# A change to a kernel

A Trainium2 kernel in raw Bass. Each change is traced through the code before it is run; then its result is given, and at the end why.

## The inputs

The reference program's inputs, by name, type and shape:

~~~text
L0_attn_x: float32 [2, 1024, 128]
L0_attn_Wq: float32 [128, 128]
L0_attn_bq: float32 [128]
L0_attn_Wk: float32 [128, 128]
L0_attn_bk: float32 [128]
L0_attn_Wv: float32 [128, 128]
L0_attn_bv: float32 [128]
L0_ffn_router_w: float32 [8, 128]
L0_ffn_w1: float32 [8, 128, 512]
L0_ffn_b1: float32 [8, 512]
L0_ffn_w2: float32 [8, 512, 128]
L0_ffn_b2: float32 [8, 128]
L0_c: float32 [2, 128]
L0_wmod: float32 [128, 768]
L1_attn_Wq: float32 [128, 1024]
L1_attn_Wk: float32 [128, 1024]
L1_attn_Wv: float32 [128, 1024]
L1_attn_Wo: float32 [1024, 128]
L1_attn_rel_emb: float32 [32, 16]
L1_ffn_wi: float32 [512, 128]
L1_ffn_bi: float32 [512]
L1_ffn_wo: float32 [128, 512]
L1_ffn_bo: float32 [128]
L1_ffn_lora_A: float32 [8, 16, 128]
L1_ffn_lora_B: float32 [8, 512, 16]
L1_ffn_gate_w: float32 [8, 128]
L1_ffn_gate_b: float32 [8]
L1_c: float32 [2, 128]
L1_wmod: float32 [128, 768]
~~~

## The kernel

This version passes the check below. Parts that the changes do not touch are left out, as marked.

~~~python
from contextlib import ExitStack
import numpy as np
import concourse.bass as bass
from concourse import mybir
F32 = mybir.dt.float32
F32R = mybir.dt.float32r
BF16 = mybir.dt.bfloat16
U32 = mybir.dt.uint32
ALU = mybir.AluOpType
ACT = mybir.ActivationFunctionType
AX = mybir.AxisListType
P = 128
B, S, D = 2, 1024, 128
TB = S // P
NT = B * TB
E = 8
F = 512
FC = F // P
N = B * S
CAP = -(-3 * N // (2 * E))
CT = CAP // P
H, DK = 16, 64
PAIRS = H // 2
R = 16
BUCKETS = 32
EPS = 1e-5
QK_SCALE = float(D) ** -0.5
NEG = -3.0e38
VEC = 2048
STRIP = S + (TB - 1) * P
CK = 512
UNITS = PAIRS * B
TILES = UNITS * TB
GROUPS = TILES // 2
FILLS = TILES // 4
RING = 3
ROWS = 64
def rel_one_hot():
    hot = np.zeros((BUCKETS, VEC), np.float32)
    for col in range(VEC - 1):
        rel = col - (S - 1)
        n = abs(rel)
        if n < 8:
# ... lines 44 to 50 stand in the diff
          L1_attn_Wq, L1_attn_Wk, L1_attn_Wv, L1_attn_Wo, L1_attn_rel_emb,
          L1_ffn_wi, L1_ffn_bi, L1_ffn_wo, L1_ffn_bo, L1_ffn_lora_A, L1_ffn_lora_B,
          L1_ffn_gate_w, L1_ffn_gate_b, L1_c, L1_wmod, out):
    with ExitStack() as ctx:
        ctx.enter_context(nc.allow_non_contiguous_dma(reason="small weight rearrangements"))
        def sb(name, shape, dt=F32):
            return ctx.enter_context(nc.sbuf_tensor(name, shape, dt))
        def ps(name, cols):
            return ctx.enter_context(nc.psum_tensor(name, [P, cols], F32))
        slots_in = nc.dram_tensor("slots_in", (E * CAP + N, D), F32, kind="Internal").ap()
        slots_out = nc.dram_tensor("slots_out", (E * CAP, D), F32, kind="Internal").ap()
        bias_vec = nc.dram_tensor("bias_vec", (H, VEC), F32, kind="Internal")
        x = sb("x", [P, NT, D])
        h_high = sb("h_high", [P, N], F32R)
        h_low = sb("h_low", [P, N], F32R)
        h_parts = (h_high, h_low)
        with nc.sbuf_tensor("arena", [P, 8 * N], F32) as arena:
            pass
        soft = sb("soft", [P, RING, 2, S])
        PTs = sb("PTs", [P, 2, 2, TB, 2 * P])
        ctxs = sb("ctxs", [P, 4, 2 * P])
        w_parts = sb("w_parts", [P, 2, 2, CK], F32R)
        hT = sb("hT", [P, N])
        ident = sb("ident", [P, P])
        mod = sb("mod", [P, 2, B, 4, D])
        modc = sb("modc", [P, 2, 4, B])
        bst = sb("bst", [P, NT, 6])
# ... lines 78 to 96 stand in the diff
        iota8 = st[:, 1, 0:E]
        def part(region, at, n):
            return region[:, at:at + n]
# ... lines 100 to 105 left out
        before = part(arena, 15876, 64).bitcast(BF16)
# ... lines 107 to 112 left out
        flat = strips[:, :, :, :].rearrange("p a h n -> p (a h n)")
        q0T, k0T = part(flat, 0, N), part(flat, N, N)
        v0 = part(flat, 2 * N, N).rearrange("p (t d) -> p t d", t=NT)
# ... lines 116 to 123 left out
        lowrank = [part(h_high, 0, 512), part(h_high, 512, 512)]
        masked = h_low[:, :].rearrange("p (j a n) -> p j a n", j=2, a=2)
        passes = ((0, 0), (1, 0), (0, 1))
        hot_wide = part(flat, 0, 8 * P).rearrange("p (j t d) -> p j t d", j=2, t=4)
        h = probs[:, :, :].rearrange("p a (t d) -> p (a t) d", d=D)
        tmp = probsT[:, :, :, :, :].rearrange("p a h k q -> p (a h k) q")
        tmp1, tmp2 = tmp[:, 0:NT, :], tmp[:, NT:2 * NT, :]
        gates = mod[:, :, :, 0:4:3, :].rearrange("p l b m d -> p (l b) m d")
# ... lines 132 to 137 left out
        rows = V1[0:ROWS, 1, 0, :]
        vec_sb = arena[0:H, 8192:8192 + VEC]
        hot_sb = arena[32:32 + BUCKETS, 8192:8192 + VEC]
# ... lines 141 to 151 stand in the diff
            if name not in sems:
                sems[name] = ctx.enter_context(nc.semaphore("s_" + name))
            return sems[name]
        C_B1, C_BQ, C_BK, C_BI, C_C, C_RW, C_GW, NROWS = 0, 32, 33, 34, 38, 42, 50, 58
        WI, LA, WO, LB = 0, 4, 5, 9
        def bc_rows(ap, n):
# ... lines 158 to 163 stand in the diff
        def out_of(f):
            mine = [g for g in range(f + 1) if (fills0[g][0] == "v") == (fills0[f][0] == "v")]
            return ("v0_out" if fills0[f][0] == "v" else "qk0_out"), len(mine)
        def load_strips(sp, p):
            sp.dma_start(strips[:, p % 2, :, :],
# ... lines 169 to 190 stand in the diff
            kind, q = chunks[c]
            act.wait_ge(ev("proj_full"), 6 * u + c + 1)
            if kind == "v":
                if u >= 2:
# ... lines 195 to 204 stand in the diff
                return
            k = 0 if kind == "q" else 2
            dve.wait_ge(ev("high_out"), 6 * u + c + 1)
            dve.scalar_tensor_tensor(out=qk[u % 2][:, k + 1, q * CK:(q + 1) * CK], in0=chunk_bank(u, c),
# ... lines 209 to 243 stand in the diff
            if i == 0:
                pe.wait_ge(ev("low_out"), 4 * u + 4)
# ... lines 246 to 249 left out
            for k in range(2):
                for m, (qp, kp) in enumerate(((0, 2), (0, 3), (1, 2))):
                    for hd in range(2):
                        mine = slice(hd * DK, hd * DK + DK)
                        ins = pe.matmul(SC[hd][:, k * CK:(k + 1) * CK], qk[u % 2][mine, qp, i * P:(i + 1) * P],
                                        qk[u % 2][mine, kp, k * CK:(k + 1) * CK], start=(m == 0), stop=(m == 2))
# ... lines 256 to 301 stand in the diff
        def pe_slot(pe, n):
            if n + 2 < TILES:
                pe_scores(pe, n + 2)
            if 0 <= n < TILES:
                pe_turn(pe, n, 0)
# ... lines 307 to 341 stand in the diff
            elif what == "turn":
# ... lines 343 to 353 stand in the diff
            dve.wait_ge(ev("scores"), m + 1)
# ... lines 355 to 392 stand in the diff
            sp.dma_start(rows[C_B1:C_B1 + 32, :], L0_ffn_b1.rearrange("e (c f) -> (e c) f", c=FC)).then_inc(ev("ld_rows"), 16)
            sp.dma_start(rows[C_BQ:C_BQ + 1, :], L0_attn_bq.unsqueeze(0)).then_inc(ev("ld_rows"), 16)
# ... lines 395 to 400 left out
            for b in range(B):
# ... lines 402 to 405 left out
            sp.dma_start(bvb, L0_attn_bv.unsqueeze(0).to_broadcast([P, D])).then_inc(ev("ld_bv"), 16)
# ... lines 407 to 411 left out
            sp.dma_start(b2b, L0_ffn_b2.unsqueeze(0).to_broadcast([P, E, D])).then_inc(ev("ld_b2"), 16)
# ... lines 413 to 424 left out
            for half in range(2):
                at = half * E * CT // 2
                sp.dma_start(slot_rows[:, at:at + E * CT // 2, :],
                             slots_in[at * P:(at + E * CT // 2) * P, :].rearrange("(t p) d -> p t d", p=P)).then_inc(ev("slots_loaded%d" % half), 16)
            for e in range(E):
                sp.wait_ge(ev("expert_out"), e + 1)
# ... lines 431 to 437 stand in the diff
                    load_strips(sp, p + 1)
            sp.dma_start(raw[:, WI:WI + FC, :], L1_ffn_wi.rearrange("(c p) d -> p c d", p=P)).then_inc(ev("ld_ffn"), 16)
# ... lines 440 to 444 left out
            sp.dma_start(bob, L1_ffn_bo.unsqueeze(0).to_broadcast([P, D])).then_inc(ev("ld_ffn"), 16)
# ... lines 446 to 454 left out
        def _(pool):
            steps = [0]
            def link(ins):
                steps[0] += 1
                ins.then_inc(ev("pool_step"), 1)
                pool.wait_ge(ev("pool_step"), steps[0])
# ... lines 461 to 480 left out
            for b in range(B):
                pool.tensor_tensor(wog[:, b, :, :], woall[:, :, :], bc_tiles(mod[:, 1, b, 0, :], PAIRS), ALU.mult).then_inc(ev("wog_ready"), 1)
            for b in range(B):
                pool.wait_ge(ev("h_ready"), 4 + 2 * b + 2)
                link(pool.tensor_tensor(tmp2[:, tiles(b), :], h[:, tiles(b), :], bc_tiles(mod[:, 0, b, 2, :], TB), ALU.mult))
                link(pool.tensor_tensor(tmp2[:, tiles(b), :], tmp2[:, tiles(b), :], bc_tiles(mod[:, 0, b, 1, :], TB), ALU.add))
            pool.wait_ge(ev("slots_zeroed"), 16)
            pool.wait_ge(ev("slot_numbers"), 1)
# ... lines 489 to 520 stand in the diff
                link(pool.tensor_copy(w_parts[:, w, 0, :], full))
                pool.tensor_tensor(w_parts[:, w, 1, :], full, w_parts[:, w, 0, :].bitcast(F32),
                                   ALU.subtract).then_inc(ev("ffn_w_split"), 1)
            for k in range(4):
                pool.wait_ge(ev("hT_ready"), 12 + k + 1)
                at = slice(k * 512, (k + 1) * 512)
                link(pool.tensor_copy(h_ffn[0][:, at], hT[:, at]))
                pool.tensor_tensor(h_ffn[1][:, at], hT[:, at], h_ffn[0][:, at].bitcast(F32),
                                   ALU.subtract).then_inc(ev("ffn_h_split"), 1)
        @block.scalar
        def _(act):
            act.wait_ge(ev("rows_turned"), 1)
            act.copy(cols[:, 0:NROWS], MI[:, 0:NROWS]).then_inc(ev("cols_ready"), 1)
            act.wait_ge(ev("cols_ready"), 1)
            act.activation(siluT, cols[:, C_C:C_C + 4], ACT.Exp, scale=-1.0).then_inc(ev("silu_exp"), 1)
            act.wait_ge(ev("w0_turned"), 1)
            act.copy(w0T.rearrange("p w d -> p (w d)"), SC[0][:, 0:384]).then_inc(ev("w0T_ready"), 1)
            def norm_roots(n, batches=(0, 1)):
                for b in batches:
                    act.wait_ge(ev("var_ready"), 2 * n + b + 1)
                    act.activation(st[:, 3, tiles(b)], st[:, 2, tiles(b)], ACT.Sqrt).then_inc(ev("root_ready"), 1)
            def norm_out(n, batches=(0, 1)):
                layer, m = n // 2, 2 * (n % 2)
                if n == 0:
# ... lines 545 to 556 stand in the diff
                act.copy(mod[:, k // 2, k % 2, :, :].rearrange("p m d -> p (m d)"), four_sc[k]).then_inc(ev("mod_copied"), 1)
            norm_out(0)
            for k in range(4):
                act.wait_ge(ev("vec_full"), k + 1)
                act.mul(vec_sb[:, k * 512:(k + 1) * 512], four[k][0:H, :], -1.0).then_inc(ev("vec_ready"), 1)
            act.wait_ge(ev("gates_ready"), 1)
            n_qk = 0
            for f, (kind, b, half) in enumerate(fills0):
                if kind == "v":
                    continue
                act.wait_ge(ev("proj0_full"), f + 1)
                dst, col = (q0T, C_BQ) if kind == "q" else (k0T, C_BK)
                act.activation(dst[:, b * S + half * 512:b * S + half * 512 + 512], four[f % 4], ACT.Identity,
                               bias=cols[:, col:col + 1]).then_inc(ev("qk0_out"), 1)
                n_qk += 1
            for i in range(NT + 2):
                if i < NT:
                    w = (i % TB + 1) * P
                    act.wait_ge(ev("nmax0"), i + 1)
# ... lines 576 to 582 stand in the diff
                    act.wait_ge(ev("pt0A_full"), j + 1)
                    if j >= 4:
                        act.wait_ge(ev("pv0"), j - 3)
                    act.copy(tmp[:, (j % 4) * TB:(j % 4) * TB + m, :].rearrange("p k q -> p (k q)"),
                             PT[0][:, 0:m * P]).then_inc(ev("pt0A_out"), 1)
            for b in range(B):
                norm_roots(1, (b,))
# ... lines 590 to 592 left out
            for k in range(0, 6, 2):
                act.wait_ge(ev("slots_turned"), k + 1)
                act.copy(slotT[:, k * 512:(k + 1) * 512], four[k % 4]).then_inc(ev("slotT_act"), 1)
            for e in range(E):
                for c in range(FC):
# ... lines 598 to 600 left out
                    act.activation(gelu[:, e % 2, c, 0:CAP], four_sc[c][:, 0:CAP], ACT.Gelu,
                                   bias=cols[:, e * FC + c:e * FC + c + 1]).then_inc(ev("gelu_out"), 1)
            norm_roots(2, (0,))
            norm_out(2, (0,))
            for c in range(6):
                act_chunk(act, 0, c)
# ... lines 607 to 615 stand in the diff
            act.wait_ge(ev("logits_shifted"), 2)
            act.activation(rt[:, 1, :, :], rt[:, 0, :, :], ACT.Exp).then_inc(ev("router_exp"), 1)
            for k in range(4):
# ... lines 619 to 621 left out
                act.copy(lowrank[0], MI[:, :]).then_inc(ev("low_ready"), 1)
                for j in range(2):
                    for c in range(FC):
# ... lines 625 to 628 left out
                        act.activation(act_r[:, j, c, :], four_sc[n % 4], ACT.Relu,
                                       bias=cols[:, C_BI + c:C_BI + c + 1]).then_inc(ev("relu_out"), 1)
        @block.vector
        def _(dve):
            steps = [0]
            def link(ins):
                steps[0] += 1
                ins.then_inc(ev("dve_step"), 1)
                dve.wait_ge(ev("dve_step"), steps[0])
            tt, ts, red = dve.tensor_tensor, dve.tensor_scalar, dve.tensor_reduce
            dve.wait_ge(ev("silu_exp"), 1)
            link(ts(siluT, siluT, 1.0, None, ALU.add))
            link(dve.reciprocal(siluT, siluT))
            tt(siluT, siluT, cols[:, C_C:C_C + 4], ALU.mult).then_inc(ev("silu_ready"), 1)
            def norm_variance(n, b):
# ... lines 644 to 646 left out
                ts(st[:, 2, tiles(b)], mv[:, tiles(b), 1], EPS, None, ALU.add).then_inc(ev("var_ready"), 1)
            def norm_stats(n, batches=(0, 1)):
                for b in batches:
# ... lines 650 to 656 stand in the diff
                    norm_variance(n, b)
            def norm_rows(n, batches=(0, 1)):
                for b in batches:
# ... lines 660 to 662 left out
                    link(dve.reciprocal(st[:, 4, tiles(b)], root))
                    link(tt(st[:, 4, tiles(b)], st[:, 4, tiles(b)], var, ALU.mult))
                    link(tt(st[:, 4, tiles(b)], st[:, 4, tiles(b)], root, ALU.add))
                    link(ts(st[:, 4, tiles(b)], st[:, 4, tiles(b)], 0.5, None, ALU.mult))
                    link(dve.reciprocal(st[:, 5, tiles(b)], st[:, 4, tiles(b)]))
                    for t in range(b * TB, b * TB + TB):
                        ins = ts(h[:, t, :], x[:, t, :], mv[:, t, 0:1], st[:, 5, t:t + 1], ALU.subtract, ALU.mult)
# ... lines 670 to 674 left out
            view = MI[:, 64:64 + 16].rearrange("p (l m b) -> p l m b", l=2, m=4)
            dve.tensor_copy(modc[:, :, 0:4:2, :], view[:, :, 0:4:2, :]).then_inc(ev("modc_ready"), 1)
            ts(modc[:, :, 1:4:2, :], view[:, :, 1:4:2, :], 1.0, None, ALU.add).then_inc(ev("modc_ready"), 1)
# ... lines 678 to 684 left out
            ts(mod[:, 0, :, 2, :], mod[:, 0, :, 2, :], 1.0, None, ALU.add).then_inc(ev("gates_ready"), 1)
            dve.wait_ge(ev("gates_ready"), 1)
            dve.wait_ge(ev("ld_bv"), 16)
            for f, (kind, b, half) in enumerate(fills0):
# ... lines 689 to 691 left out
                t0 = b * TB + 4 * half
                tt(v0[:, t0:t0 + 4, :], four[f % 4].rearrange("p (t d) -> p t d", d=D), bc_tiles(bvb, 4),
                   ALU.add).then_inc(ev("v0_out"), 1)
            dve.wait_ge(ev("consts"), 8)
            for i in range(NT + 4):
                if i < NT:
                    w = (i % TB + 1) * P
                    dve.wait_ge(ev("scores0"), i + 1)
                    link(tt(SC[i % 2][:, w - P:w], SC[i % 2][:, w - P:w], causal, ALU.add))
                    link(red(st[:, 6, i:i + 1], SC[i % 2][:, 0:w], AX.X, ALU.max))
                    ts(nmax[:, i % 4:i % 4 + 1], st[:, 6, i:i + 1], -QK_SCALE, None, ALU.mult).then_inc(ev("nmax0"), 1)
                if 2 <= i < NT + 2:
# ... lines 704 to 706 left out
                    if m > 0:
                        if j >= 4:
                            dve.wait_ge(ev("pv0"), j - 3)
                        dve.tensor_copy(tmp[:, (j % 4) * TB + 4:(j % 4) * TB + 4 + m, :].rearrange("p k q -> p (k q)"),
                                        PT[1][:, 0:m * P]).then_inc(ev("pt0B_out"), 1)
# ... lines 712 to 720 stand in the diff
                    dve.wait_ge(ev("att0_out"), j + 1)
                if i == TB + 4:
# ... lines 723 to 726 left out
            def router_probs(n):
                lg = MI[:, 0:NT * E].rearrange("p (t e) -> p t e", e=E)
                dve.wait_ge(ev("logits_full"), n + 1)
                if n == 1:
                    dve.wait_ge(ev("ld_ffn"), 16 * 9)
                    link(tt(rt[:, 0, :, :], lg, bc_tiles(gbb, NT), ALU.add))
# ... lines 733 to 735 left out
                tt(rt[:, 0, :, :], rt[:, 0, :, :], bc_rows(st[:, 7, :], E), ALU.subtract).then_inc(ev("logits_shifted"), 1)
                dve.wait_ge(ev("router_exp"), n + 1)
                link(red(st[:, 6, :], rt[:, 1, :, :], AX.X, ALU.add))
                link(dve.reciprocal(st[:, 6, :], st[:, 6, :]))
# ... lines 740 to 761 left out
            tt(slot_g, st[:, 4, :], st[:, 5, :], ALU.add).then_inc(ev("slot_numbers"), 1)
            for k in range(1, 6, 2):
                dve.wait_ge(ev("slots_turned"), k + 1)
                dve.tensor_copy(slotT[:, k * 512:(k + 1) * 512], four[k % 4]).then_inc(ev("slotT_dve"), 1)
            dve.wait_ge(ev("ld_b2"), 16)
            for e in range(E):
                dve.wait_ge(ev("expert_full"), e + 1)
                tt(slot_rows[:, e * CT:(e + 1) * CT, :], PT[e % 2][:, 0:CAP].rearrange("p (t d) -> p t d", d=D),
                   bc_tiles(b2b[:, e, :], CT), ALU.add).then_inc(ev("expert_out"), 1)
            for b in range(B):
                for q in (2 * b, 2 * b + 1):
                    quarter = slice(4 * q, 4 * q + 4)
                    dve.wait_ge(ev("gathered%d" % q), 16 * 4)
                    for t in range(4 * q, 4 * q + 4):
                        ins = dve.scalar_tensor_tensor(out=tmp1[:, t, :], in0=tmp1[:, t, :], scalar=st[:, 7, t:t + 1],
                                                       in1=mod[:, 0, b, 3, :], op0=ALU.mult, op1=ALU.mult)
                    link(ins)
                    ins = tt(x[:, quarter, :], x[:, quarter, :], tmp1[:, quarter, :], ALU.add)
# ... lines 780 to 787 left out
            for c in range(3):
                dve_chunk(dve, 0, c)
# ... lines 790 to 796 stand in the diff
                    norm_rows(3, (0,))
            norm_stats(3, (1,))
# ... lines 799 to 801 left out
            link(dve.scalar_tensor_tensor(out=rt[:, 0, :, :], in0=rt[:, 2, :, :], scalar=-2.0, in1=rt[:, 0, :, :],
                                          op0=ALU.mult, op1=ALU.add))
            first_max(st[:, 5, :], rt[:, 3, :, :])
            link(tt(rt[:, 3, :, :], rt[:, 3, :, :], rt[:, 2, :, :], ALU.subtract))
            ts(st[:, 4, :], st[:, 5, :], 1.0, None, ALU.mult).then_inc(ev("hot2_ready"), 1)
            dve.wait_ge(ev("hot2_ready"), 1)
            link(tt(st[:, 7, :], st[:, 7, :], st[:, 5, :], ALU.add))
            def write_out(k):
                dve.wait_ge(ev("y_full"), k + 1)
                y = h[:, 4 * k:4 * k + 4, :]
                dve.scalar_tensor_tensor(out=y, in0=bc_tiles(bob, 4), scalar=2.0,
                                         in1=CX[:, :].rearrange("p (t d) -> p t d", d=D), op0=ALU.mult, op1=ALU.add).then_inc(ev("y_out"), 1)
# ... lines 814 to 818 left out
                tt(x[:, 4 * k:4 * k + 4, :], x[:, 4 * k:4 * k + 4, :], y, ALU.add).then_inc(ev("y_ready"), 1)
# ... lines 820 to 824 left out
            for k in range(4):
                dve.wait_ge(ev("low_ready"), k + 1)
                tt(lowrank[1], MI[:, :], lowrank[0].bitcast(F32), ALU.subtract).then_inc(ev("low_split"), 1)
                dve.wait_ge(ev("low_split"), k + 1)
                for j in range(2):
# ... lines 830 to 833 left out
                    tt(masked[:, j, 1, :], PT[j][:, :], lowrank[1].bitcast(F32), ALU.mult).then_inc(ev("masked"), 1)
# ... lines 835 to 838 left out
                for c in range(FC):
                    dve.wait_ge(ev("relu_out"), 8 * k + FC + c + 1)
                    tt(act_r[:, 0, c, :], act_r[:, 0, c, :], act_r[:, 1, c, :], ALU.add).then_inc(ev("hidden_sum"), 1)
            write_out(3)
        @block.tensor
        def _(pe):
# ... lines 845 to 850 left out
            pe.transpose(MI[:, 0:NROWS], rows[0:NROWS, :], ident[0:NROWS, 0:NROWS]).then_inc(ev("rows_turned"), 1)
# ... lines 852 to 864 left out
            for layer in range(2):
                for n, m in enumerate((0, 1, 3, 4)):
                    at = 64 + layer * 8 + n * 2
# ... lines 868 to 883 left out
            for k in range(4):
                mm(four[k][0:H, :], rel_sb, hot_sb[:, k * 512:(k + 1) * 512], start=True, stop=True).then_inc(ev("vec_full"), 1)
            pe.wait_ge(ev("vec_ready"), 4)
            for f, (kind, b, half) in enumerate(fills0):
# ... lines 888 to 890 left out
                pe.wait_ge(ev("hT_ready"), 2 * b + half + 1)
                at = b * S + half * 512
# ... lines 893 to 901 left out
            for i in range(NT + 3):
                if i < NT:
                    b, w = i // TB, (i % TB + 1) * P
                    if i >= 2:
                        pe.wait_ge(ev("exp0"), i - 1)
# ... lines 907 to 911 left out
                if 2 <= i < NT + 2:
                    j = i - 2
                    pe.wait_ge(ev("exp0"), j + 1)
# ... lines 915 to 958 left out
            ins = mm(MI[:, P:2 * P], before, hot1b[:, 1:, :].rearrange("p t e -> p (t e)"), start=False, stop=True,
                     skip_group_check=True)
# ... lines 961 to 977 left out
            for e in range(E + 1):
# ... lines 979 to 984 left out
                if e >= 1:
# ... lines 986 to 989 left out
                    for t in range(CT):
                        for c in range(FC):
                            ins = mm(PT[d % 2][:, t * P:(t + 1) * P], gelu[:, d % 2, c, t * P:(t + 1) * P], w2[:, d, c, :],
# ... lines 993 to 996 left out
            keep_clock(four_sc[3], 24)
            norm(2, (0,))
            pe.wait_ge(ev("h_split"), 2)
# ... lines 1000 to 1002 left out
            pe.wait_ge(ev("h_split"), 4)
            pe.wait_ge(ev("wog_ready"), 2)
            for n in range(-2, TILES + 3):
# ... lines 1006 to 1012 stand in the diff
                for c in range(FC):
                    if k >= 1:
                        pe.wait_ge(ev("relu_out"), 8 * k - 3 + c)
                    for n, (wp, hp) in enumerate(passes):
                        mm(four_sc[c], w_parts[:, 0, wp, c * P:(c + 1) * P], h_ffn[hp][:, k * 512:(k + 1) * 512],
                           start=(n == 0), stop=False, skip_group_check=True)
# ... lines 1019 to 1021 left out
            def choices(k):
                if k >= 1:
                    pe.wait_ge(ev("low_split"), k)
                mm(MI[:, :], wT[:, LA, :], hT[:, k * 512:(k + 1) * 512], start=True, stop=True).then_inc(ev("low_full"), 1)
                for j in range(2):
                    if k == 0 and j == 0:
                        keep_clock(CX, 10)
# ... lines 1029 to 1077 left out
~~~

## The check

Each version is built for the chip and then run in the instruction-level simulator with its race detector on. The run must end, and the outputs must be finite and agree with the reference within bounds. A version can fail by a data race, a semaphore race, a deadlock, NaN or inf, wrong values, a read of memory that it has not written, or a refusal by the build. The simulator fills memory that was never written with NaN and refuses most reads of bytes that still belong to an earlier tile. The race detector takes semaphore waits and drains, with what follows from them, as order. Queue order serves between TensorE's matmuls and transposes, except in the row-tile case below; on another engine it does not order a compute instruction's write after an earlier compute instruction's read, whatever the distance. It also counts as data races, when nothing orders them, two engines on one PSUM bank and 32-partition quadrant, reads included; two matmuls from different row tiles of one tiling mode into one bank and quadrant; and two Pool instructions in which different Q7 cores both read or both write the same 16 partitions, the cores being counted from each operand's start partition. A wait on an engine's compute instruction covers its earlier compute instructions. Most reads of SBUF or PSUM bytes last written under another tensor's name are refused, padding included.

## Change 1, to the kernel above

~~~diff
--- before.py
+++ after.py
@@ -44,7 +44,7 @@
             bucket = n
         else:
             bucket = min(8 + (n * n // 64).bit_length() - 1, 15)
-        hot[bucket + (16 if rel > 0 else 0), col] = 1.0
+        hot[bucket + (16 if rel > 0 else 0), VEC - 2 - col] = 1.0
     return hot
 def build(nc, rel_hot, L0_attn_x, L0_attn_Wq, L0_attn_bq, L0_attn_Wk, L0_attn_bk, L0_attn_Wv, L0_attn_bv,
           L0_ffn_router_w, L0_ffn_w1, L0_ffn_b1, L0_ffn_w2, L0_ffn_b2, L0_c, L0_wmod,
@@ -78,19 +78,21 @@
         mv = sb("mv", [P, NT, 2])
         cols = sb("cols", [P, ROWS])
         probs = sb("probs", [P, 2, S])
+        raw_qk = sb("raw_qk", [P, 2, CK])
+        wo_out = sb("wo_out", [P, 2, 2, 2, D])
         qk0 = sb("qk0", [P, 4, S], F32R)
         with nc.sbuf_tensor("probsT", [P, 2, 2, TB, P], F32) as probsT:
             pass
         qk1 = sb("qk1", [P, 4, S], F32R)
         qk = (qk0, qk1)
         V1 = sb("V1", [P, 2, TB, P])
-        wpair = sb("wpair", [P, 3, P])
-        wsplit = sb("wsplit", [P, 2, 2, P], F32R)
+        wpair = sb("wpair", [P, 2, 3, P])
+        wsplit = sb("wsplit", [P, 2, 2, 2, P], F32R)
         strips = sb("strips", [P, 2, 2, STRIP])
         Rsb = sb("Rsb", [P, 1, P])
         nmax = sb("nmax", [P, 2 * RING])
-        rsum = sb("rsum", [P, 8])
-        rinv = sb("rinv", [P, 2 * RING])
+        rsum = sb("rsum", [P, 2, 8])
+        rinv = sb("rinv", [P, 2, 8])
         woall = sb("woall", [P, PAIRS, D])
         wog = sb("wog", [P, B, PAIRS, D])
         st = sb("st", [P, 8, NT])
@@ -141,11 +143,12 @@
         rel_sb = arena[32:32 + BUCKETS, 8192 + VEC:8192 + VEC + H]
         zero_rows = part(arena, 11264, E * CAP)
         SC = [ps("SC0", 2 * 512), ps("SC1", 2 * 512)]
-        PT = [ps("PTA", 512), ps("PTB", 512)]
+        PTW = ps("PT", 2 * 512)
+        PT = [PTW[:, 0:512], PTW[:, 512:1024]]
         CX = ps("CX", 512)
         MI = ps("MI", 512)
         CX0 = [CX[:, 0:P], MI[:, 0:P]]
-        four = [PT[0][:, :], PT[1][:, :], CX[:, :], MI[:, :]]
+        four = [PT[0], PT[1], CX[:, :], MI[:, :]]
         four_sc = [SC[0][:, 0:512], SC[0][:, 512:1024], SC[1][:, 0:512], SC[1][:, 512:1024]]
         sems = {}
         def ev(name):
@@ -158,6 +161,8 @@
             return ap.unsqueeze(2).to_broadcast([ap.shape[0], ap.shape[1], n])
         def bc_tiles(ap, n):
             return ap.unsqueeze(1).to_broadcast([ap.shape[0], n, ap.shape[1]])
+        def reversed_block(k):
+            return 2 * (k // 2) + 1 - k % 2
         def tiles(b):
             return slice(b * TB, (b + 1) * TB)
         fills0 = [(kind, b, half) for b in range(B) for kind in "qkv" for half in range(2)]
@@ -169,22 +174,21 @@
                          bass.AP(bias_vec, p * (2 * VEC), [[1, P], [VEC, 2], [1, STRIP]])).then_inc(ev("strips%d" % (p % 2)), 16)
         def load_weights(sp, p):
             for n, w in enumerate((L1_attn_Wq, L1_attn_Wk, L1_attn_Wv)):
-                sp.dma_start(wpair[:, n, :], w[:, bass.ts(p, P)]).then_inc(ev("ld_pair"), 16)
+                sp.dma_start(wpair[:, p % 2, n, :], w[:, bass.ts(p, P)]).then_inc(ev("ld_pair"), 16)
         chunks = [("q", 0), ("k", 0), ("q", 1), ("k", 1), ("v", 0), ("v", 1)]
+        chunk_slots = (0, 1, 2, 3, 5, 7)
+        turn_slots = (0, 1, 3, 5)
         def middle(n):
             u, i = n // TB, n % TB
-            if n < 0:
-                return "none", 0, 0
-            if n >= TILES:
-                return ("wo", FILLS - 1, 0) if n == TILES + 2 else ("none", 0, 0)
-            if u == UNITS - 1:
-                return {0: ("turn", 0, 0), 1: ("turn", 1, 0), 2: ("wo", FILLS - 3, 0), 3: ("turn", 2, 0), 4: ("turn", 3, 0),
-                        7: ("wo", FILLS - 2, 0)}.get(i, ("none", 0, 0))
-            if i < 6:
-                return "chunk", u + 1, i
-            if i == 6:
-                return ("wo", 2 * u - 1, 0) if u else ("none", 0, 0)
-            return "wo", 2 * u, 0
+            if 0 <= u < UNITS - 1 and i in chunk_slots:
+                return "chunk", u + 1, chunk_slots.index(i)
+            if u == UNITS - 1 and i in turn_slots:
+                return "turn", turn_slots.index(i), 0
+            return "none", 0, 0
+        def chunks_until(n):
+            return 6 * min(n // TB + 1, UNITS) + (sum(1 for i in chunk_slots if i <= n % TB) if n // TB < UNITS - 1 else 0)
+        def turns_until(n):
+            return sum(1 for i in turn_slots if (UNITS - 1) * TB + i <= n)
         def chunk_bank(u, c):
             return four[c % 4] if u == 0 else MI[:, :]
         def act_chunk(act, u, c):
@@ -195,10 +199,13 @@
                     act.wait_ge(ev("pv_done"), 4 * (u - 1))
                 act.copy(V1[:, u % 2, 4 * q:4 * q + 4, :].rearrange("p t d -> p (t d)"), chunk_bank(u, c)).then_inc(ev("high_out"), 1)
                 return
-            if u >= 2:
-                act.wait_ge(ev("scores"), 2 * TB * (u - 1))
-            act.mul(qk[u % 2][:, 0 if kind == "q" else 2, q * CK:(q + 1) * CK], chunk_bank(u, c),
-                    -1.0 if kind == "q" else 1.0).then_inc(ev("high_out"), 1)
+            sign = -1.0 if kind == "q" else 1.0
+            if u == 0:
+                act.mul(qk[0][:, 0 if kind == "q" else 2, q * CK:(q + 1) * CK], chunk_bank(u, c), sign).then_inc(ev("high_out"), 1)
+                return
+            if 4 * u + c >= 6:
+                act.wait_ge(ev("low_out"), 4 * u + c - 1)
+            act.mul(raw_qk[:, c % 2, :], chunk_bank(u, c), sign).then_inc(ev("high_out"), 1)
         def dve_chunk(dve, u, c):
             kind, q = chunks[c]
             if kind == "v":
@@ -209,35 +216,44 @@
                                      scalar=-1.0 if kind == "q" else 1.0,
                                      in1=qk[u % 2][:, k, q * CK:(q + 1) * CK].bitcast(F32),
                                      op0=ALU.mult, op1=ALU.subtract).then_inc(ev("low_out"), 1)
+        def pool_chunk(pool, u, c):
+            kind, q = chunks[c]
+            if kind == "v":
+                return
+            k = 0 if kind == "q" else 2
+            at = slice(q * CK, (q + 1) * CK)
+            pool.wait_ge(ev("high_out"), 6 * u + c + 1)
+            if u >= 2:
+                pool.wait_ge(ev("scores"), 2 * TB * (u - 1))
+            pool.tensor_copy(qk[u % 2][:, k, at], raw_qk[:, c % 2, :]).then_inc(ev("qk_high"), 1)
+            pool.wait_ge(ev("qk_high"), 4 * (u - 1) + c + 1)
+            pool.tensor_tensor(qk[u % 2][:, k + 1, at], raw_qk[:, c % 2, :], qk[u % 2][:, k, at].bitcast(F32),
+                               ALU.subtract).then_inc(ev("low_out"), 1)
         def pe_chunk(pe, u, c):
             kind, q = chunks[c]
-            b = u % B
+            b, p = u % B, u // B
             if c == 0 and b == 0:
-                pe.wait_ge(ev("w_split"), u // B + 1)
+                pe.wait_ge(ev("w_split"), p + 1)
             bank = chunk_bank(u, c)
             if u == 0:
                 if c >= 4:
                     pe.wait_ge(ev("low_out"), c - 3)
-            elif c == 0:
-                pe.wait_ge(ev("low_out"), 4 * u)
-                pe.wait_ge(ev("high_out"), 6 * u)
-                if u >= 2:
-                    pe.wait_ge(ev("x_added"), 2 * (u - 2) + 1)
-            elif chunks[c - 1][0] != "v":
-                pe.wait_ge(ev("low_out"), 4 * u + c)
             else:
+                n = (u - 1) * TB + chunk_slots[c]
+                if u == 1 and c == 0:
+                    pe.wait_ge(ev("low_out"), 4)
                 pe.wait_ge(ev("high_out"), 6 * u + c)
-            at = b * S + q * CK
+                if n >= 5:
+                    pe.wait_ge(ev("woB_out"), (n - 5) // 2 + 1)
             if kind == "v":
                 for t in range(4):
-                    ins = pe.matmul(bank[:, t * P:(t + 1) * P], hT[:, at + t * P:at + (t + 1) * P], wpair[:, 2, :],
-                                    start=True, stop=True)
+                    ins = pe.matmul(bank[:, t * P:(t + 1) * P], hT[:, b * S + (4 * q + t) * P:b * S + (4 * q + t + 1) * P], wpair[:, p % 2, 2, :], start=True, stop=True)
             else:
                 for n, (hp, wp) in enumerate(((0, 0), (1, 0), (0, 1))):
-                    rhs = h_parts[hp][:, at:at + CK]
+                    rhs = h_parts[hp][:, b * S + q * CK:b * S + (q + 1) * CK]
                     if kind == "q":
-                        rhs = bass.AP(h_parts[hp], at + P - 1, [[N, P], [P, CK // P], [-1, P]])
-                    ins = pe.matmul(bank, wsplit[:, wp, "qk".index(kind), :], rhs, start=(n == 0), stop=(n == 2))
+                        rhs = bass.AP(h_parts[hp], b * S + S - 1 - q * CK, [[N, P], [-1, CK]])
+                    ins = pe.matmul(bank, wsplit[:, p % 2, wp, "qk".index(kind), :], rhs, start=(n == 0), stop=(n == 2))
             ins.then_inc(ev("proj_full"), 1)
         def pe_scores(pe, n):
             u, i = n // TB, n % TB
@@ -256,46 +272,60 @@
                         if k == 1 and m == 2:
                             ins.then_inc(ev("scores"), 1)
         def pe_turn(pe, n, hd):
-            m = 2 * n + hd
-            if m == 0:
+            if n == 0 and hd == 0:
                 pe.wait_ge(ev("high_out"), 6)
-            pe.wait_ge(ev("scaled"), m + 1)
-            for half in range(2):
-                pe.wait_ge(ev("ptA_out" if half == 0 else "ptB_out"), m)
-                for t in range(4 * half, 4 * half + 4):
-                    ins = pe.transpose(PT[half][:, (t % 4) * P:(t % 4 + 1) * P], soft[:, n % RING, hd, t * P:(t + 1) * P],
-                                       ident[:, :])
-                ins.then_inc(ev("ptA_full" if half == 0 else "ptB_full"), 1)
+            pe.wait_ge(ev("exp_done"), 2 * n + hd + 1)
+            if hd == 0:
+                if n >= 1:
+                    pe.wait_ge(ev("ptB_out"), n)
+            else:
+                pe.wait_ge(ev("ptA_out"), n + 1)
+            for t in range(TB):
+                for r in range(2):
+                    mine = slice(r * DK, r * DK + DK)
+                    ins = pe.transpose(PT[r][:, t * DK:(t + 1) * DK], soft[mine, n % RING, hd, t * P:(t + 1) * P],
+                                       ident[mine, mine])
+                    if t == TB - 1:
+                        ins.then_inc(ev("ptA_full" if hd == 0 else "ptB_full"), 1)
         def pe_values(pe, g, half):
-            pe.wait_ge(ev("ptA_out" if half == 0 else "ptB_out"), 4 * g + 4)
             if half == 0:
+                pe.wait_ge(ev("ptA_out"), 2 * g + 2)
+                pe.wait_ge(ev("ptB_out"), 2 * g + 2)
                 pe.wait_ge(ev("ctx_out"), g)
+            else:
+                pe.wait_ge(ev("woA_out"), g)
             vb = g // 4 % 2
             for t in range(4 * half, 4 * half + 4):
                 for hd in range(2):
                     ins = pe.matmul(CX[hd * DK:(hd + 1) * DK, 0:2 * P], V1[:, vb, t, hd * DK:(hd + 1) * DK],
                                     PTs[:, g % 2, hd, t, :], start=(t == 0), stop=(t == TB - 1))
-            if half == 1:
-                ins.then_inc(ev("pv_done"), 1)
-        def pe_wo(pe, k):
-            u = k // 2
-            pe.wait_ge(ev("ctx_out"), 2 * k + 2)
-            pe.wait_ge(ev("x_added"), k)
-            pe.wait_ge(ev("high_out"), 6 * min(u + 2, UNITS))
-            if k >= FILLS - 2:
-                pe.wait_ge(ev("wT_ready"), 4)
-            for t in range(4):
-                ins = pe.matmul(MI[:, t * P:(t + 1) * P], ctxs[:, (2 * k + t // 2) % 4, (t % 2) * P:(t % 2 + 1) * P],
-                                wog[:, u % B, u // B, :], start=True, stop=True)
-            ins.then_inc(ev("wo_full"), 1)
+                    if half == 1 and t == TB - 1:
+                        ins.then_inc(ev("pv_done"), 1)
+        def pe_wo(pe, g):
+            u = g // 4
+            n = 2 * g + 4
+            pe.wait_ge(ev("ctx_out"), g + 1)
+            if g >= 1:
+                pe.wait_ge(ev("woB_out"), g)
+            pe.wait_ge(ev("high_out"), chunks_until(n))
+            if turns_until(n):
+                pe.wait_ge(ev("wT_ready"), turns_until(n))
+            for t in range(2):
+                for hd in range(2):
+                    mine = slice(hd * DK, hd * DK + DK)
+                    dst = CX[:, (2 + t) * P:(3 + t) * P] if hd == 0 else MI[:, t * P:(t + 1) * P]
+                    ins = pe.matmul(dst, ctxs[mine, g % 4, t * P:(t + 1) * P], wog[mine, u % B, u // B, :],
+                                    start=(hd == 1 or (g == GROUPS - 1 and t == 0)), stop=True, skip_group_check=True)
+                    if t == 1:
+                        ins.then_inc(ev("woA_full" if hd == 0 else "woB_full"), 1)
         def pe_weights(pe, j):
+            n = (UNITS - 1) * TB + turn_slots[j]
             if j == 0:
                 pe.wait_ge(ev("ld_ffn"), 16 * 9)
-                pe.wait_ge(ev("x_added"), FILLS - 3)
+                pe.wait_ge(ev("high_out"), 6 * UNITS)
             else:
                 pe.wait_ge(ev("wT_ready"), j)
-            if j == 2:
-                pe.wait_ge(ev("x_added"), FILLS - 2)
+            pe.wait_ge(ev("woB_out"), (n - 5) // 2 + 1)
             for w in range(4 * j, min(4 * j + 4, 13)):
                 ins = pe.transpose(MI[:, (w % 4) * P:(w % 4 + 1) * P], raw[:, w, :], ident[:, :])
             ins.then_inc(ev("ffn_turned"), 1)
@@ -307,35 +337,36 @@
             what, a, c = middle(n)
             if what == "chunk":
                 pe_chunk(pe, a, c)
-            elif what == "wo":
-                pe_wo(pe, a)
             elif what == "turn":
                 pe_weights(pe, a)
+            if 2 <= n < TILES + 2:
+                pe_values(pe, (n - 2) // 2, n % 2)
             if 0 <= n < TILES:
                 pe_turn(pe, n, 1)
-            if 2 <= n < TILES + 2:
-                pe_values(pe, (n - 2) // 2, n % 2)
-        def act_turned(act, n, hd):
-            act.wait_ge(ev("ptA_full"), 2 * n + hd + 1)
+            if n >= 4 and n % 2 == 0:
+                pe_wo(pe, (n - 4) // 2)
+        def turned_in(hd):
+            return PTW[:, :].rearrange("p (r t q) -> p r t q", r=2, t=TB)
+        def turned_out(n, hd):
+            dst = PTs[:, n // 2 % 2, hd, :, (n % 2) * P:(n % 2 + 1) * P]
+            return dst.rearrange("p t (r q) -> p r t q", r=2)
+        def act_turned(act, n):
+            act.wait_ge(ev("ptA_full"), 2 * n + 2)
             if n >= 4:
                 act.wait_ge(ev("pv_done"), n // 2 - 1)
-            act.copy(PTs[:, n // 2 % 2, hd, 0:4, (n % 2) * P:(n % 2 + 1) * P],
-                     PT[0][:, :].rearrange("p (t q) -> p t q", t=4)).then_inc(ev("ptA_out"), 1)
+            act.copy(turned_out(n, 0), turned_in(0)).then_inc(ev("ptA_out"), 1)
         def act_exp(act, n, hd):
             j = 2 * (n % RING) + hd
             act.wait_ge(ev("nmax_done"), 2 * n + hd + 1)
+            if n >= 8:
+                act.wait_ge(ev("rinv_done"), (n - 8) // 2 + 1)
             act.activation(soft[:, n % RING, hd, :], soft[:, n % RING, hd, :], ACT.Exp, bias=nmax[:, j:j + 1],
-                           scale=-1.0, accum_out=rsum[:, j:j + 1]).then_inc(ev("exp_done"), 1)
+                           scale=-1.0, accum_out=rsum[:, hd, n % 8:n % 8 + 1]).then_inc(ev("exp_done"), 1)
         def act_slot(act, n):
-            if n >= 4 and n % 2 == 0:
-                g = (n - 4) // 2
-                act.wait_ge(ev("pv_done"), g + 1)
-                if g >= 4:
-                    act.wait_ge(ev("wo_full"), (g - 4) // 2 + 1)
-                act.copy(ctxs[:, g % 4, :].rearrange("p (t q) -> p t q", t=2),
-                         bass.AP(CX, P - 1, [[512, P], [P, 2], [-1, P]])).then_inc(ev("ctx_out"), 1)
             if 0 <= n < TILES:
-                act_turned(act, n, 0)
+                act_turned(act, n)
+            if n + 2 < TILES:
+                act_exp(act, n + 2, 0)
             what, a, c = middle(n)
             if what == "chunk":
                 act_chunk(act, a, c)
@@ -343,11 +374,15 @@
                 act.wait_ge(ev("ffn_turned"), a + 1)
                 w = min(4, 13 - 4 * a)
                 act.copy(wT[:, 4 * a:4 * a + w, :].rearrange("p w d -> p (w d)"), MI[:, 0:w * P]).then_inc(ev("wT_ready"), 1)
-            if 0 <= n < TILES:
-                act_turned(act, n, 1)
             if n + 2 < TILES:
-                act_exp(act, n + 2, 0)
                 act_exp(act, n + 2, 1)
+            if n >= 3 and n % 2 == 1:
+                g = (n - 3) // 2
+                act.wait_ge(ev("pv_done"), 2 * g + 2)
+                if g >= 4:
+                    act.wait_ge(ev("woA_full"), g - 3)
+                    act.wait_ge(ev("woB_full"), g - 3)
+                act.copy(ctxs[:, g % 4, :], CX[:, 0:2 * P]).then_inc(ev("ctx_out"), 1)
         def dve_biased(dve, n, hd):
             u, i = n // TB, n % TB
             m, j = 2 * n + hd, 2 * (n % RING) + hd
@@ -355,38 +390,59 @@
             if n % (B * TB) == 0:
                 dve.wait_ge(ev("strips%d" % (u // B % 2)), 16 * (u // B // 2 + 1))
             if n >= RING:
-                dve.wait_ge(ev("ptB_full"), m - 2 * RING + 1)
-            at = (TB - 1 - i) * P
-            dve.tensor_tensor_reduce(soft[:, n % RING, hd, :], SC[hd][:, :], strips[:, u // B % 2, hd, at:at + S], 1.0, 3.4e38,
+                dve.wait_ge(ev("ptA_full" if hd == 0 else "ptB_full"), 2 * (n - RING) + 2)
+            dve.tensor_tensor_reduce(soft[:, n % RING, hd, :], SC[hd][:, :], strips[:, u // B % 2, hd, i * P:i * P + S], 1.0, 3.4e38,
                                      ALU.add, ALU.min, nmax[:, j:j + 1]).then_inc(ev("nmax_done"), 1)
-        def dve_turned(dve, n, hd):
-            dve.wait_ge(ev("ptB_full"), 2 * n + hd + 1)
+        def dve_turned(dve, n):
+            dve.wait_ge(ev("ptB_full"), 2 * n + 2)
             if n >= 4:
                 dve.wait_ge(ev("pv_done"), n // 2 - 1)
-            dve.tensor_copy(PTs[:, n // 2 % 2, hd, 4:8, (n % 2) * P:(n % 2 + 1) * P],
-                            PT[1][:, :].rearrange("p (t q) -> p t q", t=4)).then_inc(ev("ptB_out"), 1)
+            dve.tensor_copy(turned_out(n, 1), turned_in(1)).then_inc(ev("ptB_out"), 1)
+        def dve_wo(dve, g):
+            if g >= 2:
+                dve.wait_ge(ev("x_added"), g - 1)
+            dve.wait_ge(ev("rinv_done"), g + 1)
+            for hd, bank in ((1, MI[:, 0:2 * P]), (0, CX[:, 2 * P:4 * P])):
+                dve.wait_ge(ev("woA_full" if hd == 0 else "woB_full"), g + 1)
+                dve.tensor_tensor(wo_out[:, g % 2, hd, :, :], bank.rearrange("p (t d) -> p t d", d=D),
+                                  bc_rows(rinv[:, hd, 2 * g % 8:2 * g % 8 + 2], D),
+                                  ALU.mult).then_inc(ev("woA_out" if hd == 0 else "woB_out"), 1)
         def dve_slot(dve, n):
-            if 0 <= n + 1 < TILES:
-                j = 2 * ((n + 1) % RING)
-                dve.wait_ge(ev("exp_done"), 2 * (n + 2))
-                dve.reciprocal(rinv[:, j:j + 2], rsum[:, j:j + 2]).then_inc(ev("rinv_done"), 1)
+            if n >= 5 and n % 2 == 1:
+                dve_wo(dve, (n - 5) // 2)
             if n + 2 < TILES:
                 dve_biased(dve, n + 2, 0)
+                dve_biased(dve, n + 2, 1)
+            if n >= 4 and n % 2 == 0:
+                g = (n - 4) // 2
+                dve.wait_ge(ev("exp_done"), 4 * g + 4)
+                if g >= 4:
+                    dve.wait_ge(ev("woA_out"), g - 3)
+                dve.reciprocal(rinv[:, :, 2 * g % 8:2 * g % 8 + 2], rsum[:, :, 2 * g % 8:2 * g % 8 + 2]).then_inc(ev("rinv_done"), 1)
             if 0 <= n < TILES:
-                dve_turned(dve, n, 0)
-            if n + 2 < TILES:
-                dve_biased(dve, n + 2, 1)
-            if 0 <= n < TILES:
-                dve_turned(dve, n, 1)
+                dve_turned(dve, n)
+        def pool_add(pool, g):
+            u = g // 4
+            t0 = u % B * TB + 2 * (g % 4)
+            pool.wait_ge(ev("woB_out"), g + 1)
+            pool.tensor_tensor(x[:, t0:t0 + 2, :], x[:, t0:t0 + 2, :], wo_out[:, g % 2, 1, :, :], ALU.add).then_inc(ev("x_half"), 1)
+            pool.wait_ge(ev("x_half"), g + 1)
+            pool.wait_ge(ev("woA_out"), g + 1)
+            pool.tensor_tensor(x[:, t0:t0 + 2, :], x[:, t0:t0 + 2, :], wo_out[:, g % 2, 0, :, :], ALU.add).then_inc(ev("x_added"), 1)
+        def pool_split(pool, p):
+            pool.wait_ge(ev("ld_pair"), 48 * p + 48)
+            pool.tensor_copy(wsplit[:, p % 2, 0, :, :], wpair[:, p % 2, 0:2, :]).then_inc(ev("w_high"), 1)
+            pool.wait_ge(ev("w_high"), p + 1)
+            pool.tensor_tensor(wsplit[:, p % 2, 1, :, :], wpair[:, p % 2, 0:2, :], wsplit[:, p % 2, 0, :, :].bitcast(F32),
+                               ALU.subtract).then_inc(ev("w_split"), 1)
+        def pool_slot(pool, n):
+            if n >= 5 and n % 2 == 1:
+                pool_add(pool, (n - 5) // 2)
             what, a, c = middle(n)
             if what == "chunk":
-                dve_chunk(dve, a, c)
-            elif what == "wo":
-                u = a // 2
-                t0 = u % B * TB + 4 * (a % 2)
-                dve.wait_ge(ev("wo_full"), a + 1)
-                dve.tensor_tensor(x[:, t0:t0 + 4, :], x[:, t0:t0 + 4, :], MI[:, :].rearrange("p (t d) -> p t d", d=D),
-                                  ALU.add).then_inc(ev("x_added"), 1)
+                pool_chunk(pool, a, c)
+            if n % (B * TB) == 4 and n // (B * TB) + 1 < PAIRS:
+                pool_split(pool, n // (B * TB) + 1)
         block = ctx.enter_context(nc.Block())
         @block.sync
         def _(sp):
@@ -431,7 +487,8 @@
                 sp.dma_start(slots_out[e * CAP:(e + 1) * CAP, :].rearrange("(t p) d -> p t d", p=P),
                              slot_rows[:, e * CT:(e + 1) * CT, :]).then_inc(ev("slots_stored"), 16)
             for p in range(1, PAIRS):
-                sp.wait_ge(ev("proj_full"), 12 * p)
+                if p >= 2:
+                    sp.wait_ge(ev("proj_full"), 12 * (p - 1))
                 load_weights(sp, p)
                 sp.wait_ge(ev("nmax_done"), 2 * B * TB * p)
                 if p + 1 < PAIRS:
@@ -489,32 +546,17 @@
             for t in range(NT):
                 pool.indirect_dma_start(slots_in, bass.IndirectOffsetOnAxis(ap=slot_s[:, t:t + 1], axis=0),
                                         tmp2[:, t, :], None).then_inc(ev("scattered"), 16)
-            pool.wait_ge(ev("ld_pair"), 48)
-            pool.tensor_copy(wsplit[:, 0, :, :], wpair[:, 0:2, :]).then_inc(ev("w_high"), 1)
-            pool.wait_ge(ev("w_high"), 1)
-            pool.tensor_tensor(wsplit[:, 1, :, :], wpair[:, 0:2, :], wsplit[:, 0, :, :].bitcast(F32),
-                               ALU.subtract).then_inc(ev("w_split"), 1)
+            pool_split(pool, 0)
             pool.wait_ge(ev("slots_stored"), 16 * E)
             for t in range(NT):
                 pool.indirect_dma_start(tmp1[:, t, :], None, slots_out,
                                         bass.IndirectOffsetOnAxis(ap=slot_g[:, t:t + 1], axis=0)).then_inc(ev("gathered%d" % (t // 4)), 16)
             for k in range(4):
                 pool.wait_ge(ev("h_high"), k + 1)
-                pool.tensor_tensor(h_low[:, k * 512:(k + 1) * 512], hT[:, k * 512:(k + 1) * 512], h_high[:, k * 512:(k + 1) * 512].bitcast(F32),
-                                   ALU.subtract).then_inc(ev("h_split"), 1)
-            for n in range(TILES):
-                pool.wait_ge(ev("rinv_done"), n + 1)
-                for hd in range(2):
-                    j = 2 * (n % RING) + hd
-                    pool.tensor_scalar(soft[:, n % RING, hd, :], soft[:, n % RING, hd, :], rinv[:, j:j + 1], None,
-                                       ALU.mult).then_inc(ev("scaled"), 1)
-                if n % (B * TB) == TB - 1 and n // (B * TB) + 1 < PAIRS:
-                    p = n // (B * TB) + 1
-                    pool.wait_ge(ev("ld_pair"), 48 * p + 48)
-                    pool.tensor_copy(wsplit[:, 0, :, :], wpair[:, 0:2, :]).then_inc(ev("w_high"), 1)
-                    pool.wait_ge(ev("w_high"), p + 1)
-                    pool.tensor_tensor(wsplit[:, 1, :, :], wpair[:, 0:2, :], wsplit[:, 0, :, :].bitcast(F32),
-                                       ALU.subtract).then_inc(ev("w_split"), 1)
+                at = slice(reversed_block(k) * 512, (reversed_block(k) + 1) * 512)
+                pool.tensor_tensor(h_low[:, at], hT[:, at], h_high[:, at].bitcast(F32), ALU.subtract).then_inc(ev("h_split"), 1)
+            for n in range(-2, TILES + 4):
+                pool_slot(pool, n)
             pool.wait_ge(ev("wT_ready"), 4)
             for w, at in enumerate((WI, LB)):
                 full = wT[:, at:at + FC, :].rearrange("p c d -> p (c d)")
@@ -545,12 +587,16 @@
                     act.wait_ge(ev("modc_ready"), 2)
                 for k in [2 * b + half for b in batches for half in range(2)]:
                     act.wait_ge(ev("h_turned"), 4 * n + k + 1)
-                    act.activation(hT[:, k * 512:(k + 1) * 512], four_sc[k], ACT.Identity,
+                    dst = hT[:, k * 512:(k + 1) * 512]
+                    if n == 2:
+                        dst = bass.AP(hT, reversed_block(k) * 512 + 511, [[N, P], [-1, 512]])
+                    act.activation(dst, four_sc[k], ACT.Identity,
                                    scale=modc[:, layer, m + 1, k // 2:k // 2 + 1],
                                    bias=modc[:, layer, m, k // 2:k // 2 + 1]).then_inc(ev("hT_ready"), 1)
                     if n == 2:
                         act.wait_ge(ev("hT_ready"), 4 * n + k + 1)
-                        act.copy(h_high[:, k * 512:(k + 1) * 512], hT[:, k * 512:(k + 1) * 512]).then_inc(ev("h_high"), 1)
+                        at = slice(reversed_block(k) * 512, (reversed_block(k) + 1) * 512)
+                        act.copy(h_high[:, at], hT[:, at]).then_inc(ev("h_high"), 1)
             norm_roots(0)
             for k in range(4):
                 act.wait_ge(ev("mod_full"), k + 1)
@@ -576,7 +622,7 @@
                     if i >= 2:
                         act.wait_ge(ev("pt0B_full"), i - 1)
                     act.activation(probs[:, i % 2, 0:w], SC[i % 2][:, 0:w], ACT.Exp, bias=nmax[:, i % 4:i % 4 + 1],
-                                   scale=QK_SCALE, accum_out=rsum[:, i % 8:i % 8 + 1]).then_inc(ev("exp0"), 1)
+                                   scale=QK_SCALE, accum_out=rsum[:, 0, i % 8:i % 8 + 1]).then_inc(ev("exp0"), 1)
                 if i >= 2:
                     j = i - 2
                     m = min(j % TB + 1, 4)
@@ -607,9 +653,10 @@
                 if c == 0:
                     norm_roots(2, (1,))
             norm_out(2, (1,))
-            for n in range(-2, TILES + 3):
+            for n in range(-2, TILES + 2):
                 act_slot(act, n)
-            norm_roots(3, (0,))
+                if n == TILES - 1:
+                    norm_roots(3, (0,))
             norm_out(3, (0,))
             norm_roots(3, (1,))
             norm_out(3, (1,))
@@ -650,7 +697,7 @@
                     if n == 0:
                         dve.wait_ge(ev("ld_x%d" % b), 16)
                     if n == 3:
-                        dve.wait_ge(ev("x_added"), FILLS - 2 + 2 * b)
+                        dve.wait_ge(ev("x_added"), GROUPS - 4 + 4 * b)
                     for t in range(b * TB, b * TB + TB):
                         ins = dve.bn_stats(bst[:, t, :], x[:, t, :])
                     link(ins)
@@ -712,9 +759,9 @@
                 if i >= 4:
                     j = i - 4
                     dve.wait_ge(ev("pv0"), j + 1)
-                    link(dve.reciprocal(rinv[:, j % 4:j % 4 + 1], rsum[:, j % 8:j % 8 + 1]))
+                    link(dve.reciprocal(rinv[:, 0, j % 4:j % 4 + 1], rsum[:, 0, j % 8:j % 8 + 1]))
                     link(dve.scalar_tensor_tensor(out=Rsb[:, 0, :], in0=CX0[j % 2],
-                                                  scalar=rinv[:, j % 4:j % 4 + 1], in1=mod[:, 0, j // TB, 0, :],
+                                                  scalar=rinv[:, 0, j % 4:j % 4 + 1], in1=mod[:, 0, j // TB, 0, :],
                                                   op0=ALU.mult, op1=ALU.mult))
                     ins = tt(x[:, j, :], x[:, j, :], Rsb[:, 0, :], ALU.add)
                     ins.then_inc(ev("att0_out"), 1)
@@ -790,7 +837,7 @@
             norm_rows(2, (1,))
             for c in range(3, 6):
                 dve_chunk(dve, 0, c)
-            for n in range(-2, TILES + 3):
+            for n in range(-2, TILES + 4):
                 dve_slot(dve, n)
                 if n == TILES - 1:
                     norm_stats(3, (0,))
@@ -1006,7 +1053,7 @@
                 pe_slot(pe, n)
             for b in range(B):
                 norm(3, (b,))
-                pe.wait_ge(ev("x_added"), FILLS)
+                pe.wait_ge(ev("x_added"), GROUPS)
                 logits(1, C_GW, (b,))
             def base(k):
                 pe.wait_ge(ev("ffn_h_split"), k + 1)
~~~

### Trace

1. The hunks in order.
 - `hot[...]` column becomes `VEC - 2 - col`.
 - New `raw_qk` and `wo_out`. `wpair`, `wsplit`, `rsum` and `rinv` grow.
 - `PTA` and `PTB` become one two-bank `PT`.
 - `load_weights` uses slot `p % 2`, and `middle` gets slot tables.
 - `act_chunk` writes `raw_qk`. `pool_chunk` splits it into `qk`, with semaphores `qk_high` and `low_out`.
 - `pe_chunk` reads h reversed. `pe_turn` works in 64-row halves.
 - `pe_values` increments `pv_done` twice per group.
 - `pe_wo` works per head into CX and MI (`woA_*`, `woB_*`).
 - ACT, DVE and Pool slots are reordered. Scaling by 1/sum moves after wo.
 - SP loads weights for p=1 with no wait.
 - `hT`, `h_high` and `h_low` of norm 2 are stored reversed.

2. Are the reversals consistent? `reversed_block` gives 1,0,3,2, and the AP starts at +511 with step -1, so column s lands at 1023-s within its batch. The q operand starts at `b * S + S - 1 - q * CK` with step -1, which restores the original order; k and v stay reversed. The strip index is p + i*128 + k' = query + 1023 - key. The new table puts rel = 1023 - index there, which is key - query. The old form gave the same. The largest index is 127+896+1023 = 2046, inside VEC. The values hold.

3. Row tiles in `pe_turn`: r=0 reads partitions 0-63 into `PT[0]`, r=1 reads 64-127 into `PT[1]`, so each row tile has its own bank. Head 0 waits `ptB_out` n, head 1 waits `ptA_out` n+1. The readers wait for 2n+2, which needs both halves. `turned_in` and `turned_out` both have shape p,2,8,64.

4. PSUM bits in CX. `pe_wo` head 0 uses `start=False` between the two halves of values for group g+1. The half-0 start of slot n=2g+4 has cleared the whole bank in all four quadrants, so columns 256-511 are overwritten, and the open accumulation in columns 0-255 keeps its bits; the Trainium skill's PSUM page says a `first_mm` clears the bank on the quadrants written. The last group (n=TILES+2) has no values before it, and `t == 0` starts there. The numbers come out right.

5. CX collisions: `pe_values` half 1 of group g+1 waits `woA_out` g+1, which is DVE's read. Half 0 waits `ctx_out`. wo(g) waits `ctx_out` g+1. MI: a chunk at slot n waits `(n - 5) // 2 + 1`, the number of wo's issued before it (n=5 gives 1). wo waits `chunks_until(n)`. These pairs are ordered.

6. Is `pv_done` under-waited? `act_turned` waits `n // 2 - 1`, yet the count is now two per group. At n=6, group 1 needs 4 and the wait is 2. ACT at slot 5, however, ran the ctx copy of g=1 behind `pv_done` 2g+2 = 4. DVE follows `ptB_full`, whose transposes waited `ptA_out`. For V1 with u=2, ACT slot 9 waited 8 before the v chunk at slot 13. The weak counts are covered by other waits.

7. Rings. `raw_qk` slot c%2: the wait `low_out` 4u+c-1 equals the count after the reader two chunks earlier (u=1, c=2: 5). `rsum` slot n%8 waits the reciprocal of group (n-8)//2. `rinv` waits `woA_out` g-3. `wo_out` waits `x_added` g-1. No cycle appears: at slot 5, `dve_wo(0)` comes first in DVE's slot and needs PE slot 4 only.

8. Weight loading. The removed line made p=1 wait `proj_full` 12. Now `if p >= 2:` lets SP issue p=1 once it has passed `expert_out` 8. Both p=0 and p=1 post on `ld_pair`, and Pool's `pool_split(pool, 0)` waits `ld_pair` 48. Can p=1's increments meet that wait? The `expert_out` chain goes back through the slot loads to Pool's scatters, which stand before the split in Pool's queue, so nothing in that chain shows that Pool passed 48. The Trainium skill's DMA page warns that two in-flight DMAs sharing a semaphore can fill each other's count. Unless an omitted line closes it, this is a semaphore race. For p=2 it closes: SP first waits `nmax_done` 32, and `dve_wo(4)` before it waits `x_added` 3, made in Pool slot 9, after slot 4's split.

9. Space, since about 11.6 KiB is added with nothing removed. Bytes per partition:
 - x, h_high, h_low: 24576.
 - The arena region: soft 24576 + PTs 32768 + ctxs 4096 + w_parts 8192 = 69632, above the arena's own 65536.
 - hT 8192, ident 512, mod 8192, modc 64, bst 384, mv 128, cols 256, probs 8192: running total 120128.
 - raw_qk 2*512*4 = 4096 and wo_out 2*2*2*128*4 = 4096: 128320.
 - qk0 16384, qk1 16384 (over probsT's 16384), V1 8192: 169280.
 - wpair 3072, wsplit 4096, strips 2*2*1920*4 = 30720: 207168.
 - Rsb 512, nmax 24, rsum 64, rinv 64, woall 4096, wog 8192, st 512: 220632.

10. The limit: the Trainium skill's SBUF page gives 224 KiB active per partition, less 16 KiB of DMA-descriptor scratch, leaving about 208 KiB = 212992. The scratch is relevant because Pool issues indirect DMAs. The old total is 220632 - 11848 = 208784, which fits with 4208 to spare, in agreement with the passing version. The new total exceeds the limit by 7640 bytes even before padding. Both reuse regions are already counted once only, and omitted lines 100-105 can add to the total but not reduce it. The one uncertainty is whether this build sets a smaller scratch.

11. Other operands: Pool touches SBUF only (`raw_qk`, `qk`, `x`, `wo_out`). PSUM stays at eight banks: SC 4, PT 2, CX, MI. `dve_wo` has one PSUM input per instruction. These are legal.

12. Ranking: the SBUF overflow of step 9 comes first, at allocation, on every schedule. If the space were granted, the shared `ld_pair` count of step 8 would be the next fault. The forecast is that the build refuses the kernel for lack of SBUF space.

Verdict before the run: the build refuses it (chance of passing: 14 in 100).

### Result

The version passed the check. It also gave the right result on a Trainium2 chip.

## Why change 1 passed

A near version deadlocked:

~~~text
DeadlockException: Deadlock detected!
simulate(): machine quiescent with 50 timeline(s) still parked — deadlock:
  core 0 I-14902: parked on SemWait { wait: SyncWait { sync_type: semaphore, id: 150, ant_name: Some("s_woA_out"), wait_mode: sem_ge_imm, wait_value: Some(63), wait_reg: None }, receive_overhead_ns: 29 }
  core 0 I-155: parked on SemWait { wait: SyncWait { sync_type: semaphore, id: 129, ant_name: Some("s_y_ready"), wait_mode: sem_ge_imm, wait_value: Some(1), wait_reg: None }, receive_overhead_ns: 0 }
[cut]
~~~

From that version to this one:

~~~diff
--- before.py
+++ after.py
@@ -656,5 +656,6 @@
             for n in range(-2, TILES + 2):
                 act_slot(act, n)
-            norm_roots(3, (0,))
+                if n == TILES - 1:
+                    norm_roots(3, (0,))
             norm_out(3, (0,))
             norm_roots(3, (1,))
~~~

The easiest place to break was the tail, where DVE enters the next norm before finishing its slots. `TILES` is 128. After `dve_slot(127)`, DVE runs `norm_stats(3, (0,))` and `norm_rows(3, (0,))`. Norm_rows' wait on the root is unprinted, but it consumes `root`.

The near version called `norm_roots(3, (0,))` after ACT's loop. ACT slot 129 copies group 63 and waits `pv_done` 128. PE's `pe_values(63, 1)` makes that count, and waits `woA_out` 63, the message's value. That is group 62, read by `dve_wo(62)` in DVE slot 129, behind norm_rows. So ACT waited for PE, PE for DVE, and DVE for ACT's root. I-14902 is likely that PE wait; `s_y_ready` 1 is downstream.

Here `if n == TILES - 1:` gives the root after `act_slot(127)`. Its `var_ready` needs `x_added` 60 (`GROUPS - 4`), made from group 59, whose DVE and Pool slots are 123. ACT slot 127 needs `pv_done` 126, hence `woA_out` 62, which `dve_wo(61)` gives at the start of DVE slot 127. Nothing waits forward.

The rule comes from the code: each engine's stream blocks at a wait.

The trace in hindsight. Step 10 went wrong: "The new total exceeds the limit by 7640 bytes". The 220632 bytes recount correctly, and so does the growth of 11848. The 212992 limit was taken from the Trainium skill's "≈208 KiB usable" without evidence that this build reserves the full 16 KiB of scratch. The old total, 208784, fits either limit and confirmed neither. Against the active 224 KiB (229376) there are 8744 bytes spare. The skill's usable figure and the result disagree; the printed code does not give the build's limit, so a certain refusal did not follow.

Step 7's "No cycle appears" rested on slot 5. Step 4 looked at slot `TILES+2` for its PSUM bits only; no step traced the waits of the last slots, or the moved `norm_roots(3, (0,))`, which step 1 does not name. Tracing `woA_out` 63 back to DVE slot 129 would have shown the real risk.

Step 8's `ld_pair` race is not in the passing version by the detector's result. The printed lines do not show what closes it.

To carry over. When a change moves a handoff to a later slot of a pipelined loop, trace the last slots of every engine, with any work placed between them, for a wait that runs back round to its own engine.
